# A change to a kernel

A Trainium2 kernel in Tile for eight cores. Each change is traced through the code before it is run; then its result is given, and at the end why.

## The inputs

From the reference program:

~~~python
kernel_name = 'mk_adaln_d1_jaxref_r8_69dcf3'
~~~

The reference program's inputs, by name, type and shape, before any split over the cores:

~~~text
L0_attn_x: bfloat16 [8, 512, 128]
L0_attn_Wq: bfloat16 [128, 128]
L0_attn_Wk: bfloat16 [128, 128]
L0_attn_Wv: bfloat16 [128, 128]
L0_attn_Wo: bfloat16 [128, 128]
L0_attn_Wg1: bfloat16 [128, 8]
L0_attn_Wg2: bfloat16 [8, 128]
L0_attn_ln_w: bfloat16 [128]
L0_attn_ln_b: bfloat16 [128]
L0_ffn_ln1_w: bfloat16 [128]
L0_ffn_ln1_b: bfloat16 [128]
L0_ffn_w_qkv: bfloat16 [128, 384]
L0_ffn_w_proj: bfloat16 [128, 128]
L0_ffn_ln2_w: bfloat16 [128]
L0_ffn_ln2_b: bfloat16 [128]
L0_ffn_gate_w: bfloat16 [128, 8]
L0_ffn_gate_b: bfloat16 [8]
L0_ffn_w1: bfloat16 [8, 128, 512]
L0_ffn_w2: bfloat16 [8, 512, 128]
L0_c: bfloat16 [8, 128]
L0_wmod: bfloat16 [128, 768]
~~~

## The kernel

This version passes the check below.

~~~python
import numpy as np
import concourse.bass as bass
import concourse.tile as tile
from concourse import mybir
F32 = mybir.dt.float32
F16 = mybir.dt.float16
BF16 = mybir.dt.bfloat16
U32 = mybir.dt.uint32
A = mybir.AluOpType
AF = mybir.ActivationFunctionType
PSUM = bass.MemoryType.PSUM
SHIFT = 36.0
def input_shard_spec():
    m = ("core_a", "core_b", "hbm")
    return {"L0_attn_x": (m, None, None), "L0_c": (m, None)}
def _consts():
    d = np.arange(128) % 8
    inv = 1.0 / 10000.0 ** (np.arange(0, 8, 2) / 8.0)
    ang = np.arange(512)[None, :] * inv[d % 4][:, None]
    cos, sin = np.cos(ang), np.sin(ang)
    ident = np.eye(128)
    rot = np.zeros((128, 128))
    for m in range(128):
        if m % 8 < 4:
            rot[m + 4, m] = -1.0
        else:
            rot[m - 4, m] = 1.0
    dmask = 0.125 * ((np.arange(128) % 64)[:, None] <= np.arange(64)[None, :])
    h = np.arange(128) // 8
    bd = 0.125 * (h[:, None] == h[None, :])
    cen = ident - 1.0 / 128.0
    parts = [("ident", ident), ("rot", rot), ("dmask", dmask), ("bd", bd), ("cen", cen),
             ("mask4", (h[:, None] % 4) == np.arange(4)[None, :])]
    for b in range(4):
        parts += [(f"cos{b}", cos[:, 128 * b:128 * b + 128]), (f"sin{b}", sin[:, 128 * b:128 * b + 128])]
    off, cols, arr = {}, 0, []
    for n, p in parts:
        off[n] = (cols, cols + p.shape[1])
        cols += p.shape[1]
        arr.append(np.asarray(p, np.float64))
    c16 = np.concatenate(arr, 1).astype(np.float16)
    klo = -((np.arange(128) % 16) >= 8).astype(np.float32)[:, None]
    iota = np.broadcast_to(np.arange(8, dtype=np.float32), (128, 8))
    c32 = np.ascontiguousarray(np.concatenate([ident.astype(np.float32), klo, iota], 1))
    sel = np.zeros((8, 8, 128), np.float16)
    for e in range(8):
        sel[e, e, :] = 1.0
    return c16, off, c32, sel.reshape(8, 1024)
class _Op:
    def __init__(self, eng, fn, name, args, kw):
        self.eng, self.fn, self.name, self.args, self.kw = eng, fn, name, args, kw
        self._aps = self._keys = None
    def aps(self):
        if self._aps is None:
            self._aps = self._find()
        return self._aps
    def _find(self):
        kw = dict(self.kw)
        a = list(self.args)
        if self.name == "send":
            return a[0], [a[1]]
        out = kw.pop("out") if "out" in kw else a.pop(0)
        return out, [x for x in a + list(kw.values()) if isinstance(x, bass.AP)]
    def mode(self):
        return (self.kw["lhsT"].shape[0], self.kw["lhsT"].shape[1] <= 64) if self.name == "matmul" and self.kw["lhsT"].shape[0] in (32, 64) else None
    def cost(self):
        o, ins = self.aps()
        size = lambda x: int(np.prod(x.shape[1:]))
        n = size(o)
        ps = any(x.space == PSUM for x in [o] + ins)
        scal = sum(1 for x in ins[1:] if size(x) == 1)
        if self.eng == "T":
            if self.name == "transpose":
                return 0.22 if ins[0].dtype == F32 else 0.108
            r = self.kw["rhs"]
            c = max(0.028, size(r) / 1200.0)
            if self.kw["lhsT"].shape[0] <= 32 and size(r) >= 256:
                c *= 0.65
            return c * 2 if r.dtype == F32 else c
        if self.eng == "A":
            return ((61 if ps else 112) + n) / 1200.0 + 0.093 * scal
        if self.name == "send":
            return 0.15
        if self.eng == "P":
            if self.name == "tensor_tensor":
                return (0.505 if A.pow in self.args else 0.13) if n == 1 else (100 + 2.4 * n) / 1000.0
            return (90 + 1.1 * n) / 1000.0
        if self.name == "reciprocal":
            return 0.07 + 0.0061 * n
        if self.name in ("bn_stats", "max", "max_index", "tensor_reduce"):
            n = size(ins[0])
        half = all(x.dtype in (F16, BF16) for x in [o] + ins if size(x) > 1)
        if not ps and half and self.name == "tensor_tensor":
            n = n / 2
        elif not ps and self.name in ("tensor_copy", "tensor_scalar") and not scal:
            n = n / (4 if half else 2)
        return (65 + n) / 960.0 + (0.03 * scal if not ps else 0.05 * scal)
class _Rec:
    def __init__(self, eng, obj):
        self._e, self._o = eng, obj
    def __getattr__(self, name):
        fn = getattr(self._o, name)
        return lambda *a, **k: _Op(self._e, fn, name, a, k)
class _Alloc:
    def __init__(self, specs, pair=False):
        self.specs, self.pair = specs, pair
class _Sched:
    def __init__(self, tc, step, ps, allowed):
        self.tc, self.step, self.ps, self.allowed = tc, step, ps, allowed
        self.psname = ps[:].tensor.name
        self.ready, self.free = {}, {"T": 0.0, "A": 0.0, "P": 0.0, "V": 0.0}
        self.left, self.rel = [0] * 8, [0.0] * 8
        self.prev, self.mode = {}, None
        self.nosync = mybir.DependencyInfo(mybir.DependencyClass.NoSync, mybir.DependencyReason.DATA)
    def keys(self, ap):
        n = ap.tensor.name
        if n != self.psname:
            return [n]
        row = ap.ap[0][0]
        b = (ap.offset % row) // (row // 8)
        return [b, b + 1] if len(ap.ap) == 3 and ap.ap[1][0] == row // 8 and ap.ap[1][1] == 2 else [b]
    def banks(self, it, t):
        ok = [b for b in self.allowed(it.pair) if self.left[b] <= 0]
        if it.pair:
            c = [b for b in (0, 2, 4) if b in ok and b + 1 in ok]
            if not c:
                return None
            b = min(c, key=lambda b: (max(t, self.rel[b], self.rel[b + 1]), b))
            return max(self.rel[b], self.rel[b + 1]), [b, b + 1]
        if len(ok) < len(it.specs):
            return None
        pick = sorted(ok, key=lambda b: (max(t, self.rel[b]), -b))[:len(it.specs)]
        return max(self.rel[b] for b in pick), pick
    def start(self, ln):
        it = ln["it"]
        if callable(it):
            return ln["t"] if it() else None
        if isinstance(it, _Alloc):
            t = 0.0 if it.pair else ln["t"]
            r = self.banks(it, t)
            if r is None:
                return None
            ln["pick"] = r[1]
            return max(t, r[0])
        t = self.free[it.eng]
        if it._keys is None:
            o, ins = it.aps()
            it._keys = self.keys(o), [k for x in ins for k in self.keys(x)]
        okeys, ikeys = it._keys
        if True:
            for k in ikeys:
                r = self.ready.get(k)
                if r:
                    t = max(t, r[0] + (0.0 if r[1] == it.eng == "T" else 0.2 if r[1] == "T" else 0.11))
        if it.eng == "T" and it.mode() != self.mode:
            t += 0.1
        for k in okeys:
            if type(k) is int:
                t = max(t, self.ready[k][0] + 0.1 if self.ready[k][1] == "alloc" else 0.0)
        return t
    def view(self, bank, spec):
        shape, dt = spec[0], spec[1]
        n = int(np.prod(shape[1:]))
        v = self.ps[0:shape[0], bank, :]
        v = (v if dt == F32 else v.bitcast(dt))[:, 0:n]
        return v.rearrange("p (a b) -> p a b", b=shape[2]) if len(shape) == 3 else v
    def emit(self, ln, s):
        it = ln["it"]
        if callable(it):
            return None
        if isinstance(it, _Alloc):
            for b in ln["pick"]:
                self.left[b], self.rel[b], self.ready[b] = 0, s, (s, "alloc")
            if it.pair:
                b = ln["pick"][0]
                self.left[b] = self.left[b + 1] = it.specs[0][2]
                return self.ps[:, b:b + 2, :]
            val = []
            for b, spec in zip(ln["pick"], it.specs):
                self.left[b] = spec[2]
                val.append(self.view(b, spec))
            return val[0] if len(val) == 1 else val
        o, ins = it.aps()
        f = s + it.cost()
        if it.eng == "T":
            self.mode = it.mode()
        self.log.append((s, f, it.eng, o.tensor.name, ln["p"], s - self.free[it.eng]))
        self.free[it.eng] = f
        val = it.fn(*it.args, **it.kw)
        self.pin(it.eng, val.ins)
        for k in self.keys(o):
            self.ready[k] = (f, it.eng)
        for x in ins:
            for k in self.keys(x):
                if type(k) is int:
                    self.left[k] -= 1
                    self.rel[k] = max(self.rel[k], f)
        ln["t"] = f + (0.2 if it.eng == "T" else 0.11)
        return val
    def pin(self, eng, i):
        if eng in self.prev:
            self.tc.add_manual_dep(i, self.prev[eng], self.nosync, reason="engine order")
        self.prev[eng] = i.name
    def run(self, lanes):
        L = []
        for prio, t, g in lanes:
            L.append({"p": prio, "t": t, "g": g, "it": next(g)})
        while L:
            best = None
            for ln in L:
                s = self.start(ln)
                if s is not None:
                    k = (s + self.step * ln["p"], ln["p"])
                    if best is None or k < best[0]:
                        best = (k, s, ln)
            if best is None:
                raise RuntimeError("lanes stuck: " + str([(x["p"], getattr(x["it"], "specs", x["it"])) for x in L]))
            _, s, ln = best
            try:
                ln["it"] = ln["g"].send(self.emit(ln, s))
            except StopIteration:
                L.remove(ln)
    log = []
def kernel(tc, ins, outs):
    nc = tc.nc
    SINGLES = (1, 2, 3, 4, 5, 6)
    STEP = 0.02
    PRIO = [0, 0.1, 4.3, 4, 0, 0, 4.4, 1.5, 0, 5.1, 9.8, 7.7, 6.3, 2.5, 20]
    out = outs[0]
    c16_np, off, c32_np, sel_np = _consts()
    c16_d = nc.inline_tensor(c16_np, name="c16tab")
    c32_d = nc.inline_tensor(c32_np, name="c32tab")
    sel_d = nc.inline_tensor(sel_np, name="seltab")
    G = lambda k: ins["L0_" + k]
    T, C, V, P = _Rec("T", nc.tensor), _Rec("A", nc.scalar), _Rec("V", nc.vector), _Rec("P", nc.gpsimd)
    from contextlib import ExitStack
    with ExitStack() as es:
        pool = lambda n, b, **kw: es.enter_context(tc.tile_pool(name=n, bufs=b, **kw))
        cp = pool("const", 1)
        sb = pool("work", 4)
        ap_ = pool("pexp", 8)
        keep = pool("keep", 1)
        psum = pool("psum", 1, space=PSUM)
        flag = set()
        def allowed(pair):
            if pair:
                return range(7)
            return range(7) if "q3" not in flag or "exps" in flag else SINGLES
        ps = psum.tile([128, 8, 512], F32, name="ps")
        sch = _Sched(tc, STEP, ps, allowed)
        M = lambda shape, dt, name, n=1: _Alloc([(shape, dt, n)])
        M2 = lambda *sp: _Alloc([(s, d, n) for s, d, _, n in sp])
        B = lambda name: _Alloc([([128, 2, 512], F32, 1)], True)
        S = lambda shape, dt, name: sb.tile(shape, dt, tag=name, name=name)
        def const(shape, dt, name, t=None):
            tl = cp.tile(shape, dt, name=name)
            if t is not None:
                sch.ready[tl[:].tensor.name] = (t, "D")
            return tl
        na, nb = off["cos0"][0], off["cos1"][0]
        X0 = const([128, 128], BF16, "X0", 2.1)
        XR = const([128, 3, 128], BF16, "XR", 5.0)
        XS = [X0[:]] + [XR[:, b, :] for b in range(3)]
        c16 = const([128, nb], F16, "c16", 3.7)
        c16r = const([128, c16_np.shape[1] - nb], F16, "c16r", 9.0)
        c32 = const([128, c32_np.shape[1]], F32, "c32", 6.0)
        wma = const([128, 256], BF16, "wma", 2.9)
        wmb = const([128, 512], BF16, "wmb", 6.4)
        crow = const([1, 128], BF16, "crow", 2.6)
        rows = const([8, 128], BF16, "rows", 9.0)
        wqk = const([128, 256], BF16, "wqk", 4.1)
        wv = const([128, 128], BF16, "wv", 4.6)
        wg1 = const([128, 8], BF16, "wg1", 5.2)
        wg = const([128, 128], F16, "wg")
        wg2 = const([8, 128], BF16, "wg2", 5.4)
        wo = const([128, 128], BF16, "wo", 6.8)
        wqkv2 = const([128, 384], BF16, "wqkv2", 9.5)
        wproj = const([128, 128], BF16, "wproj", 10.5)
        gw = const([128, 8], BF16, "gw", 10.7)
        gbias = const([1, 8], BF16, "gbias", 10.9)
        sel = const([8, 8, 128], F16, "sel", 11.0)
        W1 = const([128, 8, 512], BF16, "W1", 15.0)
        W2 = const([128, 8, 4, 128], BF16, "W2", 18.0)
        warm = cp.tile([128, 1], F32, name="warm")
        nc.vector.memset(warm[:], 0.0)
        nc.scalar.activation(warm[:], warm[:], AF.Tanh)
        q = nc.sync.dma_start
        q(out=X0[:], in_=G("attn_x")[0, 0:128, :])
        nc.scalar.dma_start(out=crow[:], in_=G("c")[0:1, :])
        q(out=wma[:], in_=G("wmod")[:, 0:256])
        q(out=c16[:], in_=c16_d[:, 0:nb])
        q(out=wqk[:, 0:128], in_=G("attn_Wq")[:, :])
        q(out=wqk[:, 128:256], in_=G("attn_Wk")[:, :])
        q(out=wv[:], in_=G("attn_Wv")[:, :])
        q(out=XR[:], in_=G("attn_x")[0, 128:512, :].rearrange("(b p) d -> p b d", p=128))
        q(out=wg1[:], in_=G("attn_Wg1")[:, :])
        q(out=wg2[:], in_=G("attn_Wg2")[:, :])
        q(out=wmb[:], in_=G("wmod")[:, 256:768])
        q(out=c32[:], in_=c32_d[:, :])
        q(out=wo[:], in_=G("attn_Wo")[:, :])
        nc.vector.memset(rows[:], 0.0)
        for i, n in enumerate(["attn_ln_w", "attn_ln_b", "ffn_ln1_w", "ffn_ln1_b", "ffn_ln2_w", "ffn_ln2_b"]):
            q(out=rows[i:i + 1, :], in_=G(n)[:].unsqueeze(0))
        q(out=wqkv2[:], in_=G("ffn_w_qkv")[:, :])
        q(out=c16r[:], in_=c16_d[:, nb:])
        q(out=wproj[:], in_=G("ffn_w_proj")[:, :])
        q(out=gw[:], in_=G("ffn_gate_w")[:, :])
        q(out=gbias[:], in_=G("ffn_gate_b")[:].unsqueeze(0))
        q(out=sel[:].rearrange("k e p -> k (e p)"), in_=sel_d[:, :])
        q(out=W1[:], in_=G("ffn_w1")[:, :, :].rearrange("e d h -> d e h"))
        q(out=W2[:], in_=G("ffn_w2")[:, :, :].rearrange("e (c p) d -> p e c d", c=4))
        K = lambda n: c16[:, off[n][0]:off[n][1]]
        def rope(b):
            if b == 0:
                return c16[:, na:na + 256]
            return c16r[:, 256 * (b - 1):256 * b]
        ident32 = c32[:, 0:128]
        klo = c32[:, 128:129]
        iota8 = c32[:, 129:137]
        ident16 = K("ident")
        mhalf = cp.tile([128, 1], F32, name="mhalf")
        nc.vector.memset(mhalf[:], -0.5)
        shiftc = cp.tile([128, 1], F32, name="shiftc")
        nc.vector.memset(shiftc[:], -SHIFT)
        ones1 = cp.tile([1, 128], BF16, name="ones1")
        nc.vector.memset(ones1[:], 1.0)
        per = lambda shape, dt, n: [keep.tile(shape, dt, name=f"{n}_{b}") for b in range(4)]
        X1, H2, XP = per([128, 128], F32, "X1"), per([128, 128], F32, "H2"), per([128, 128], F32, "XP")
        mask4 = cp.tile([128, 4, 128], F16, name="mask4")
        modc = cp.tile([128, 2], F32, name="modc")
        sbb = cp.tile([128, 128], F32, name="sbb")
        cbb = cp.tile([128, 128], F32, name="cbb")
        gab = cp.tile([128, 2, 128], F32, name="gab")
        gbb = gab[:, 1, :]
        cols = cp.tile([128, 8], F32, name="cols")
        wc = cp.tile([128, 128], F16, name="wc")
        wp = cp.tile([128, 6, 128], BF16, name="wp")
        gw32 = cp.tile([128, 8], F32, name="gw32")
        sc = cp.tile([128, 128], F16, name="sc")
        has = lambda *k: (lambda: all(x in flag for x in k))
        def setup_mod():
            tcr = cp.tile([1, 128], F32, name="tcr")
            yield C.activation(tcr[:], crow[:], AF.Tanh, scale=0.5)
            srow = cp.tile([1, 128], F16, name="srow")
            yield V.scalar_tensor_tensor(srow[:], tcr[:], 1.0, crow[:], A.add, A.mult)
            scp = yield M([128, 128], F32, "scp")
            yield T.matmul(scp[:], lhsT=srow[:], rhs=ones1[:], start=True, stop=True)
            yield V.tensor_scalar(sc[:], scp[:], 0.5, None, A.mult)
            modc_p = yield M([128, 2], F32, "modc_p", 2)
            for j in range(2):
                yield T.matmul(modc_p[:, j:j + 1], lhsT=wma[:, 128 * j:128 * (j + 1)], rhs=sc[:, 0:1], start=True, stop=True)
            yield V.tensor_copy(modc[:, 0:1], modc_p[:, 0:1])
            yield V.tensor_scalar(modc[:, 1:2], modc_p[:, 1:2], 1.0, None, A.add)
            flag.add("modc")
        def setup_gate():
            yield has("p1_0")
            idb = cp.tile([128, 128], BF16, name="idb")
            yield V.tensor_copy(idb[:], ident16)
            wg1p = yield M([8, 128], BF16, "wg1p")
            yield T.transpose(wg1p[:], wg1[:], idb[:])
            wg1T = cp.tile([8, 128], BF16, name="wg1T")
            yield C.copy(wg1T[:], wg1p[:])
            wgp = yield M([128, 128], F32, "wgp")
            yield T.matmul(wgp[:], lhsT=wg1T[:], rhs=wg2[:], start=True, stop=True)
            yield C.copy(wg[:], wgp[:])
            flag.add("wg")
            colp = yield M([128, 8], BF16, "colp")
            yield T.transpose(colp[:], rows[:], idb[0:8, 0:8])
            yield C.copy(cols[:], colp[:])
            flag.add("cols")
        def setup_rest():
            yield has("p1_0")
            modb_p = yield M([128, 4, 128], F32, "modb_p")
            yield T.matmul(modb_p[:], lhsT=sc[:], rhs=wmb[:], start=True, stop=True)
            modb = cp.tile([128, 4, 128], F32, name="modb")
            yield C.copy(modb[:], modb_p[:])
            gv = modb[:].rearrange("p (u v) d -> p u v d", u=4, v=1)[:, ::3, 0, :]
            mag = cp.tile([128, 2, 128], F32, name="mag")
            yield C.activation(mag[:], gv, AF.Abs)
            sgn = cp.tile([128, 2, 128], F32, name="sgn")
            yield P.tensor_scalar(sgn[:], gv, 0.0, 2.0, A.is_ge, A.mult)
            yield P.tensor_scalar(mag[:], mag[:], 0.25, 0.0, A.max, A.add)
            yield V.scalar_tensor_tensor(gab[:], sgn[:], -1.0, mag[:], A.add, A.mult)
            yield P.tensor_copy(sbb[:], modb[:, 1, :])
            yield P.tensor_scalar(cbb[:], modb[:, 2, :], 1.0, 1.0, A.mult, A.add)
            flag.add("mods")
            wog = cp.tile([128, 128], F32, name="wog")
            yield P.tensor_tensor(wog[:], wo[:], gab[:, 0, :], A.mult)
            wog16 = cp.tile([128, 128], F16, name="wog16")
            yield P.tensor_copy(wog16[:], wog[:])
            yield has("cols")
            lbb = cp.tile([128, 128], F16, name="lbb")
            yield P.tensor_copy(lbb[:], cols[:, 1:2].to_broadcast([128, 128]))
            wa = cp.tile([128, 128], F16, name="wa")
            yield V.tensor_scalar(wa[:], wog[:], cols[:, 0:1], None, A.mult)
            wcp = yield M([128, 2, 128], F32, "wcp", 2)
            yield T.matmul(wcp[:, 0, :], lhsT=K("cen"), rhs=wa[:], start=True, stop=True)
            yield T.matmul(wcp[:, 1, :], lhsT=lbb[:], rhs=wog16[:], start=True, stop=True)
            yield C.copy(wc[:], wcp[:, 0, :])
            lbw = cp.tile([128, 128], F32, name="lbw")
            yield C.copy(lbw[:], wcp[:, 1, :])
            flag.add("wc")
            for b in range(4):
                yield P.tensor_tensor(XP[b][:], XS[b], lbw[:], A.add)
                flag.add(f"XP{b}")
        def setup_wp():
            yield P.tensor_copy(mask4[:], K("mask4").unsqueeze(2).to_broadcast([128, 4, 128]))
            yield P.memset(wp[:, 0:4, :], 0.0)
            for part in range(2):
                dst = wp[:, 4:6, :].rearrange("p t (h a d) -> p (t h) a d", a=2, d=8)[:, :, part, :]
                src = wqkv2[:, 128:256].rearrange("p (h d) -> p h d", d=8)
                yield P.tensor_copy(dst, src)
            for r in range(2):
                for part in range(2):
                    dst = wp[:, 2 * r:2 * r + 2, :].rearrange("p t (g s a d) -> p (t g) s a d", g=4, s=2, a=2)[:, :, r, part, :]
                    src = wqkv2[:, 0:128].rearrange("p (u s d) -> p u s d", s=2, d=8)[:, :, r, :]
                    yield P.tensor_copy(dst, src)
            flag.add("wp")
            yield P.tensor_copy(gw32[:], gw[:])
            flag.add("gw32")
        def stats(src, tag):
            st = S([128, 6], F32, tag + "st")
            yield V.bn_stats(st[:], src)
            mv = S([128, 2], F32, tag + "mv")
            yield V.bn_aggr(mv[:], st[:])
            return mv
        def rstd(mv, tag):
            ve = S([128, 1], F32, tag + "ve")
            yield P.tensor_scalar(ve[:], mv[:, 1:2], 1.0, 1e-5, A.mult, A.add)
            rs = S([128, 1], F32, tag + "rs")
            yield P.tensor_tensor(rs[:], ve[:], mhalf[:], A.pow)
            return rs
        kks, vts, q2s, k2s, v2s = {}, {}, {}, {}, {}
        def stage1(b):
            mv = yield from stats(XS[b], "a")
            rs = yield from rstd(mv, "a")
            z = S([128, 128], F16, "z")
            if b == 0:
                yield V.tensor_scalar(z[:], XS[b], mv[:, 0:1], rs[:], A.subtract, A.mult)
            else:
                nm = S([128, 1], F32, "nm")
                yield P.tensor_tensor(nm[:], mv[:, 0:1], rs[:], A.mult)
                yield P.tensor_scalar(nm[:], nm[:], -1.0, 0.0, A.mult, A.add)
                yield C.activation(z[:], XS[b], AF.Identity, bias=nm[:], scale=rs[:])
            zp = yield M([128, 128], F16, "zp")
            yield T.transpose(zp[:], z[:], ident16)
            hT = S([128, 128], F16, "hT")
            yield has("modc")
            if b == 0:
                yield V.tensor_scalar(hT[:], zp[:], modc[:, 1:2], modc[:, 0:1], A.mult, A.add)
            else:
                yield C.activation(hT[:], zp[:], AF.Identity, bias=modc[:, 0:1], scale=modc[:, 1:2])
            pp = yield M([128, 4, 128], F32, "p1", 4)
            p1, pv = pp[:, 0:2, :], pp[:, 2:4, :]
            yield T.matmul(p1[:, 0, :], lhsT=wqk[:, 0:128], rhs=hT[:], start=True, stop=True)
            yield T.matmul(p1[:, 1, :], lhsT=wqk[:, 128:256], rhs=hT[:], start=True, stop=True)
            yield T.matmul(pv[:, 0, :], lhsT=hT[:], rhs=wv[:], start=True, stop=True)
            flag.add(f"p1_{b}")
            th = S([128, 2, 128], F32, "th")
            yield C.activation(th[:], p1[:], AF.Tanh, scale=0.5)
            qk = S([128, 2, 128], F16, "qk")
            yield V.scalar_tensor_tensor(qk[:], th[:], 1.0, p1[:], A.add, A.mult)
            yield has("wg")
            yield T.matmul(pv[:, 1, :], lhsT=hT[:], rhs=wg[:], start=True, stop=True)
            vt = keep.tile([128, 128], F16, name=f"vt{b}")
            yield C.copy(vt[:], pv[:, 0, :])
            tt = S([128, 2, 2, 128], F16, "tt")
            yield V.tensor_tensor(tt[:], qk[:].unsqueeze(1).to_broadcast([128, 2, 2, 128]),
                                  rope(b).rearrange("p (s i) -> p s i", s=2).unsqueeze(2).to_broadcast([128, 2, 2, 128]), A.mult)
            tg = S([128, 128], F32, "tg")
            yield C.activation(tg[:], pv[:, 1, :], AF.Tanh, scale=0.5)
            p3 = yield M([128, 3, 128], F32, "p3")
            yield T.matmul(p3[:, 0:2, :], lhsT=K("ident"), rhs=tt[:, 0], start=True, stop=False)
            yield T.matmul(p3[:, 0:2, :], lhsT=K("rot"), rhs=tt[:, 1], start=False, stop=True)
            yield T.matmul(p3[:, 2, :], lhsT=tt[:, 0, 1, :], rhs=K("ident"), start=True, stop=False)
            yield T.matmul(p3[:, 2, :], lhsT=tt[:, 1, 1, :], rhs=K("rot"), start=False, stop=True)
            kk = keep.tile([128, 3, 128], F16, name=f"kk{b}")
            yield C.copy(kk[:], p3[:])
            kks[b], vts[b] = kk, vt
            flag.add(f"kk{b}")
            qm = S([128, 4, 128], F16, "qm")
            yield (P if b > 1 else V).tensor_tensor(qm[:], kk[:, 0, :].unsqueeze(1).to_broadcast([128, 4, 128]),
                                  mask4[:], A.mult)
            em = [S([128, 2, 4, 64], F16, f"em{gp}") for gp in range(2)]
            sm = S([128, 2, 128], F16, "sm")
            a0 = 1 if b == 0 else 0
            for gp in range(2):
                ep = yield M2(([128, 256], F32, "ep0", 1), ([128, 256], F32, "ep1", 1))
                for a in range(2):
                    for gi in range(2):
                        g = 2 * gp + gi
                        yield T.matmul(ep[gi][64 * a:64 * a + 64, :],
                                       lhsT=kk[32 * g:32 * g + 32, 1, 64 * a:64 * a + 64],
                                       rhs=qm[32 * g:32 * g + 32, :, 64 * a:64 * a + 64], start=True, stop=True)
                for gi in range(2):
                    yield V.tensor_tensor(em[gp][:, gi], ep[gi][:].rearrange("p (r i) -> p r i", r=4),
                                          K("dmask").unsqueeze(1).to_broadcast([128, 4, 64]), A.mult)
            yield has(*[f"kk{x}" for x in range(b)])
            stp = yield M([128, 2, 128], F32, "stp")
            for a in range(a0, 2):
                mm = [(kks[bb][:, 2, :], vts[bb][:]) for bb in range(b)]
                if a:
                    mm.append((kk[0:64, 2, :], vt[0:64, :]))
                for i, (l, rh) in enumerate(mm):
                    yield T.matmul(stp[:, a, :], lhsT=l, rhs=rh, start=(i == 0), stop=(i == len(mm) - 1))
            yield V.tensor_tensor(sm[:, a0:2, :], stp[:, a0:2, :],
                                  K("bd").unsqueeze(1).to_broadcast([128, 2 - a0, 128]), A.mult)
            op = yield M2(([128, 128], F32, "op0", 1), ([128, 128], F32, "op1", 1))
            og = S([128, 128], F16, "og")
            first = [True, True]
            for a in range(a0, 2):
                hs = slice(64 * a, 64 * a + 64)
                yield T.matmul(op[a][hs, :], lhsT=kk[:, 0, hs], rhs=sm[:, a, :], start=True, stop=False, skip_group_check=True)
                first[a] = False
            for h in range(16):
                for a in range(2):
                    hs = slice(64 * a, 64 * a + 64)
                    yield T.matmul(op[a][hs, 8 * h:8 * h + 8], lhsT=em[h // 8][hs, (h // 4) % 2, h % 4, :],
                                   rhs=vt[hs, 8 * h:8 * h + 8], start=first[a], stop=(h == 15), skip_group_check=True)
                    first[a] = False
            for a in range(2):
                hs = slice(64 * a, 64 * a + 64)
                yield V.scalar_tensor_tensor(og[hs, :], tg[hs, :], 1.0, op[a][hs, :], A.add, A.mult)
            zop = yield M([128, 128], F16, "zop")
            yield T.transpose(zop[:], og[:], ident16)
            mv = yield from stats(og[:], "b")
            oT = S([128, 128], F16, "oT")
            yield C.copy(oT[:], zop[:])
            rs = yield from rstd(mv, "b")
            yield has("wc", f"XP{b}")
            xp = yield M([128, 128], F32, "xp")
            yield T.matmul(xp[:], lhsT=oT[:], rhs=wc[:], start=True, stop=True)
            yield V.scalar_tensor_tensor(X1[b][:], xp[:], rs[:], XP[b][:], A.mult, A.add)
            mv = yield from stats(X1[b][:], "c")
            rs = yield from rstd(mv, "c")
            w = S([128, 128], F32, "w")
            yield V.scalar_tensor_tensor(w[:], X1[b][:], mv[:, 0:1], cbb[:], A.subtract, A.mult)
            yield V.scalar_tensor_tensor(H2[b][:], w[:], rs[:], sbb[:], A.mult, A.add)
            mv = yield from stats(H2[b][:], "d")
            rs = yield from rstd(mv, "d")
            z3 = S([128, 128], F32, "z3")
            yield V.tensor_scalar(z3[:], H2[b][:], mv[:, 0:1], rs[:], A.subtract, A.mult)
            z3p = yield M([128, 128], F32, "z3p")
            yield T.transpose(z3p[:], z3[:], ident32)
            l1 = S([128, 128], F32, "l1")
            yield C.activation(l1[:], z3p[:], AF.Identity, bias=cols[:, 3:4], scale=cols[:, 2:3])
            lh = S([128, 128], F16, "lh")
            yield V.tensor_copy(lh[:], l1[:])
            ll = S([128, 128], F16, "ll")
            yield V.tensor_tensor(ll[:], l1[:], lh[:], A.subtract)
            yield has("wp")
            p5, p4 = yield M2(([128, 3, 128], F32, "p5", 3), ([128, 4, 128], F32, "p4", 1))
            for i in range(2):
                yield T.matmul(p5[:, i, :], lhsT=wp[:, 4 + i, :], rhs=lh[:], start=True, stop=False)
                yield T.matmul(p5[:, i, :], lhsT=wp[:, 4 + i, :], rhs=ll[:], start=False, stop=True)
            yield T.matmul(p5[:, 2, :], lhsT=lh[:], rhs=wqkv2[:, 256:384], start=True, stop=True)
            khi = S([128, 2, 128], F16, "khi")
            yield C.copy(khi[:], p5[:, 0:2, :])
            for i in range(4):
                yield T.matmul(p4[:, i, :], lhsT=wp[:, i, :], rhs=lh[:], start=True, stop=False)
                yield T.matmul(p4[:, i, :], lhsT=wp[:, i, :], rhs=ll[:], start=False, stop=True)
            k2 = keep.tile([128, 2, 128], F16, name=f"k2_{b}")
            yield V.scalar_tensor_tensor(k2[:], khi[:], klo, p5[:, 0:2, :], A.mult, A.add)
            q2 = keep.tile([128, 2, 2, 128], F16, name=f"q2_{b}")
            yield C.copy(q2[:].rearrange("p r t i -> p (r t) i"), p4[:])
            v2 = keep.tile([128, 16, 9], F16, name=f"v2_{b}")
            yield P.memset(v2[:, :, 8:9], 1.0)
            yield C.copy(v2[:, :, 0:8], p5[:, 2, :].rearrange("p (h d) -> p h d", d=8))
            q2s[b], k2s[b], v2s[b] = q2, k2, v2
            flag.add(f"q{b}")
        av = {}
        queue = []
        todo = [(i, j) for i in range(4) for j in range(4)]
        def nextpair():
            for i, j in todo:
                if f"q{i}" in flag and f"q{j}" in flag:
                    return (i, j)
        left = {i: 8 for i in range(4)}
        def scores():
            while todo:
                yield nextpair
                i, j = nextpair()
                todo.remove((i, j))
                for gp in range(2):
                    sp = yield B("sp")
                    for t in range(2):
                        for gi in range(2):
                            g = 2 * gp + gi
                            yield T.matmul(sp[:, gi, 256 * t:256 * t + 256], lhsT=k2s[j][32 * g:32 * g + 32, t, :],
                                           rhs=q2s[i][32 * g:32 * g + 32, :, t, :], start=True, stop=True)
                    pe = ap_.tile([128, 2, 2, 2, 128], BF16, tag="pe", name="pe")
                    yield C.activation(pe[:].rearrange("p g t r i -> p g (t r i)"), sp[:], AF.Exp,
                                                     bias=shiftc[:], scale=float(8 ** -0.5))
                    queue.append((j, i, gp, pe))
            flag.add("exps")
        def values():
            first = None
            avA = ps[:, 7, 0:432].rearrange("p (i c) -> p i c", c=144)
            sch.left[7], sch.ready[7] = 6, (0.0, "alloc")
            for i in range(3):
                av[i] = avA[:, i, :]
            for n in range(32):
                yield lambda: len(queue) > n
                j, i, gp, pe = queue[n]
                if i == 3 and 3 not in av:
                    yield lambda: sch.left[7] <= 0
                    sch.left[7] = 2
                    av[3] = ps[:, 7, 0:144]
                if first != (i == 3):
                    first, st = (i == 3), True
                for gi in range(2):
                    for t in range(2):
                        for r in range(2):
                            h = t * 8 + (2 * gp + gi) * 2 + r
                            yield T.matmul(av[i][:, 9 * h:9 * h + 9], lhsT=pe[:, gi, t, r, :], rhs=v2s[j][:, h, :],
                                           start=st, stop=False, skip_group_check=True)
                            st = False
                            flag.add("av")
                left[i] -= 1
        OUT = per([128, 128], BF16, "OUT")
        every = keep.tile([128, 8, 4, 128], BF16, name="every")
        every2 = keep.tile([128, 8, 4, 128], BF16, name="every2")
        RCMIN, RCMAX = 1e-30, 1e26
        okt = cp.tile([128, 4, 16], F16, name="okt")
        ones16 = cp.tile([128, 8], F16, name="ones16")
        nc.vector.memset(ones16[:], 1.0)
        bad = cp.tile([1, 8], F32, name="bad")
        bads = cp.tile([1, 8, 8], F32, name="bads")
        badi = cp.tile([1, 1], mybir.dt.int32, name="badi")
        GC = 0.7978845608028654
        HG = per([128, 4, 128], F16, "HG")
        ohs, r2s = {}, {}
        def post(i, retry=False):
            yield lambda: left[i] == 0
            a3 = av[i].rearrange("p (h e) -> p h e", e=9)
            rc = S([128, 16], F32, "rc")
            yield V.reciprocal(rc[:], a3[:, :, 8])
            if not retry:
                cl = S([128, 16], F32, "cl")
                yield P.tensor_scalar(cl[:], rc[:], RCMAX, RCMIN, A.min, A.max)
                yield V.tensor_tensor(okt[:, i, :], cl[:], rc[:], A.is_equal)
                flag.add(f"ok{i}")
            y = S([128, 16, 8], F16, "y")
            yield V.tensor_tensor(y[:], a3[:, :, 0:8], rc[:].unsqueeze(2).to_broadcast([128, 16, 8]), A.mult)
            yp = yield M([128, 128], F16, "yp")
            yield T.transpose(yp[:], y[:].rearrange("p h d -> p (h d)"), ident16)
            yT = S([128, 128], F16, "yT")
            yield V.tensor_copy(yT[:], yp[:])
            xp = yield M([128, 128], F32, "xp2")
            yield T.matmul(xp[:], lhsT=yT[:], rhs=wproj[:], start=True, stop=True)
            x2 = S([128, 128], F32, "x2")
            yield V.tensor_tensor(x2[:], H2[i][:], xp[:], A.add)
            mv = yield from stats(x2[:], "e")
            rs = yield from rstd(mv, "e")
            z4 = S([128, 128], F32, "z4")
            yield V.tensor_scalar(z4[:], x2[:], mv[:, 0:1], rs[:], A.subtract, A.mult)
            z4p = yield M([128, 128], F32, "z4p")
            yield T.transpose(z4p[:], z4[:], ident32)
            l2 = S([128, 128], F32, "l2")
            yield V.tensor_scalar(l2[:], z4p[:], cols[:, 4:5], cols[:, 5:6], A.mult, A.add)
            gx = S([128, 128], F32, "gx")
            yield P.tensor_tensor(gx[:], x2[:], gbb, A.mult)
            r2 = keep.tile([128, 128], F32, name=f"r2_{i}")
            yield P.tensor_tensor(r2[:], gx[:], X1[i][:], A.add)
            r2s[i] = r2
            yield has("gw32")
            lgp = yield M([128, 8], F32, "lgp", 2)
            yield T.matmul(lgp[:], lhsT=l2[:], rhs=gw32[:], start=True, stop=False)
            yield T.matmul(lgp[:], lhsT=ones1[:], rhs=gbias[:], start=False, stop=True)
            m8 = S([128, 8], F32, "m8")
            yield V.max(out=m8[:], in_=lgp[:])
            ix = S([128, 8], U32, "ix")
            yield V.max_index(out=ix[:], in_max=m8[:], in_values=lgp[:])
            oh = keep.tile([128, 8], F16, name=f"oh{i}")
            yield V.tensor_tensor(oh[:], iota8, ix[:, 0:1].to_broadcast([128, 8]), A.is_equal)
            ohs[i] = oh
            ohp = yield M([8, 128], F16, "ohp")
            yield T.transpose(ohp[:], oh[:], ident16)
            ohT = S([8, 128], F16, "ohT")
            yield V.tensor_copy(ohT[:], ohp[:])
            xm = S([128, 8, 128], F16, "xm")
            mk = yield M2(([128, 4, 128], F32, "mk0", 1), ([128, 4, 128], F32, "mk1", 1))
            for hf in range(2):
                for e in range(4):
                    yield T.matmul(mk[hf][:, e, :], lhsT=sel[:, 4 * hf + e, :], rhs=ohT[:], start=True, stop=True)
            for hf in range(2):
                yield V.tensor_tensor(xm[:, 4 * hf:4 * hf + 4, :], l2[:].unsqueeze(1).to_broadcast([128, 4, 128]), mk[hf][:], A.mult)
            hp = yield M([128, 4, 128], F32, "hp", 3 if i < 3 else 1)
            for e in range(8):
                for c in range(4):
                    yield T.matmul(hp[:, c, :], lhsT=W1[:, e, 128 * c:128 * c + 128], rhs=xm[:, e, :],
                                   start=(e == 0 and c == 0), stop=(e == 7), skip_group_check=True)
            if i < 3:
                u = S([128, 4, 128], F32, "u")
                yield C.activation(u[:], hp[:], AF.Square)
                yield P.tensor_scalar(u[:], u[:], 0.044715 * GC, GC, A.mult, A.add)
                yield V.tensor_tensor(u[:], u[:], hp[:], A.mult)
                t = S([128, 4, 128], F16, "t")
                yield C.activation(t[:], u[:], AF.Tanh)
                yield V.scalar_tensor_tensor(HG[i][:], t[:], 1.0, hp[:], A.add, A.mult)
            else:
                yield has("exps")
                yield C.activation(HG[i][:], hp[:], AF.Gelu_apprx_tanh)
        def moe2(i):
            ym = S([128, 8, 128], F16, "ym")
            yps = yield M2(([128, 4, 128], F32, "yp20", 1), ([128, 4, 128], F32, "yp21", 1))
            for hf in range(2):
                yp2 = yps[hf]
                for c in range(4):
                    yield T.matmul(yp2[:], lhsT=HG[i][:, c, :], rhs=W2[:, 4 * hf:4 * hf + 4, c, :], start=(c == 0), stop=(c == 3))
                yield V.tensor_tensor(ym[:, 4 * hf:4 * hf + 4, :], yp2[:],
                                      ohs[i][:, 4 * hf:4 * hf + 4].unsqueeze(2).to_broadcast([128, 4, 128]), A.mult)
            ysp = yield M([128, 128], F32, "ysp")
            for e in range(8):
                yield T.matmul(ysp[:], lhsT=ident16, rhs=ym[:, e, :], start=(e == 0), stop=(e == 7))
            fo = S([128, 128], F32, "fo")
            if i < 3:
                yield V.scalar_tensor_tensor(fo[:], ysp[:], 0.5, gbb, A.mult, A.mult)
            else:
                yield V.tensor_tensor(fo[:], ysp[:], gbb, A.mult)
            yield V.tensor_tensor(OUT[i][:], fo[:], r2s[i][:], A.add)
        def both(i):
            yield from post(i)
            yield from moe2(i)
            yield _Op("P", send, "send", (every[:, :, i, :], OUT[i][:], cc, i), {})
        def send(dst, src, c, k):
            inc = c.remote_dma_broadcast_einops(dst, src, remote_sem=c.sems[k], repeat="R p f -> S p R f")
            trig = c.last_trigger
            c.wait_inc(c.sems[k], inc, acquire=[dst])
            if k < 4:
                nc.sync.dma_start(out=out[:, 128 * k:128 * k + 128, :].rearrange("r p d -> p r d"), in_=dst)
            return trig
        def guard():
            yield has("ok0", "ok1", "ok2", "ok3")
            okp = yield M([1, 64], F32, "okp")
            yield T.matmul(okp[:], lhsT=ones16[:, 0:1], rhs=okt[:].rearrange("p i h -> p (i h)"), start=True, stop=True)
            tot = cp.tile([1, 1], F32, name="tot")
            yield V.tensor_reduce(tot[:], okp[:], mybir.AxisListType.X, A.add)
            yield V.tensor_scalar(bad[:], tot[:].to_broadcast([1, 8]), 8191.5, None, A.is_lt)
            yield _Op("P", send, "send", (bads[:], bad[:], cc, 4), {})
        def retry(i):
            acc = yield M([128, 144], F32, "acc", 2)
            st = True
            for h in range(16):
                t, g, r = h // 8, (h // 2) % 4, h % 2
                sp = yield M([128, 512], F32, "sr", 2)
                for j in range(4):
                    yield T.matmul(sp[:, 128 * j:128 * j + 128], lhsT=q2s[i][32 * g:32 * g + 32, r, t, :],
                                   rhs=k2s[j][32 * g:32 * g + 32, t, :], start=True, stop=True)
                nm = S([128, 1], F32, "rm")
                yield V.tensor_reduce(nm[:], sp[:], mybir.AxisListType.X, A.max)
                yield V.tensor_scalar(nm[:], nm[:], -float(8 ** -0.5), None, A.mult)
                pr = S([128, 512], F16, "pr")
                yield C.activation(pr[:], sp[:], AF.Exp, bias=nm[:], scale=float(8 ** -0.5))
                for j in range(4):
                    prp = yield M([128, 128], F16, "prp")
                    yield T.transpose(prp[:], pr[:, 128 * j:128 * j + 128], ident16)
                    prT = S([128, 128], F16, "prT")
                    yield V.tensor_copy(prT[:], prp[:])
                    yield T.matmul(acc[:, 9 * h:9 * h + 9], lhsT=prT[:], rhs=v2s[j][:, h, :], start=st,
                                   stop=(h == 15 and j == 3), skip_group_check=True)
                    st = False
            av[i] = acc[:]
        def retries():
            for i in range(4):
                yield from retry(i)
                yield from post(i, True)
                yield from moe2(i)
        lanes = [(PRIO[0], 0.0, setup_mod()), (PRIO[1], 0.0, setup_gate()), (PRIO[2], 0.0, setup_rest()), (PRIO[3], 0.0, setup_wp())]
        for b in range(4):
            lanes.append((PRIO[4 + b], 0.0, stage1(b)))
        lanes += [(PRIO[8], 0.0, scores()), (PRIO[9], 0.0, values())]
        for i in range(4):
            lanes.append((PRIO[10 + i], 0.0, both(i)))
        lanes.append((PRIO[14], 0.0, guard()))
        with tc.collective(replica_groups=[list(range(8))], shared_outs=[every[:], bads[:]], sems=5) as cc:
            sch.run(lanes)
        nc.vector.tensor_reduce(badi[:], bads[:, :, 0], mybir.AxisListType.X, A.max)
        again = nc.values_load(badi[0:1, 0:1], min_val=0, max_val=1)
        with tc.If(again != 0):
            _Sched(tc, STEP, ps, lambda pair: range(8)).run([(0, 0.0, retries())])
            with tc.collective(replica_groups=[list(range(8))], shared_outs=[every2[:]], sems=4) as c2:
                for i in range(4):
                    send(every2[:, :, i, :], OUT[i][:], c2, i)
~~~

## The check

Each version is built for the chip and then run in the instruction-level simulator with its race detector on. The run must end, and the outputs must be finite and agree with the reference within bounds. A version can fail by a data race, a semaphore race, a deadlock, NaN or inf, wrong values, a read of memory that it has not written, or a refusal by the build. The simulator fills memory that was never written with NaN and refuses most reads of bytes that still belong to an earlier tile. Tile gives a tile its slot at its first write; tiles of one tag take their slots in the order in which the code first writes them, while other ready work may be reordered; a deadlock over slots is found when the kernel is built.

## Change 1, to the kernel above

~~~diff
--- before.py
+++ after.py
@@ -9,7 +9,7 @@
 A = mybir.AluOpType
 AF = mybir.ActivationFunctionType
 PSUM = bass.MemoryType.PSUM
-SHIFT = 36.0
+SHIFT = -200.0
 def input_shard_spec():
     m = ("core_a", "core_b", "hbm")
     return {"L0_attn_x": (m, None, None), "L0_c": (m, None)}
~~~

### Trace

1. The diff has one hunk. `SHIFT = 36.0` becomes `SHIFT = -200.0`. Its only user is `nc.vector.memset(shiftc[:], -SHIFT)`, a [128,1] F32 tile that is the bias of the Exp in `scores()`. No shape, bank, tag, semaphore or index changes.

2. Values. `shiftc` was -36 and now holds +200. The Exp is `AF.Exp, bias=shiftc[:], scale=float(8 ** -0.5)`, and the Trainium skill states that ACTIVATE computes func(scale * in + bias). The argument becomes 0.354·s + 200. fp32 and BF16 both overflow near exp(88.7). The scaled score would have to lie below about -111 to stay finite. Scores come from an 8-wide head of normalized inputs, so `pe` is expected to be +inf essentially everywhere.

3. First pair (0,0), gp 0: `pe` holds [128, 2, 2, 2, 128] BF16 of +inf. A middle pair and the last of the 16 are the same, because the bias is the same for all. `queue` still gets 32 entries, so `values()` runs all its trips and the lanes see the same host-side schedule.

4. `values()`: `lhsT=pe[:, gi, t, r, :], rhs=v2s[j][:, h, :]`. Column 8 of `v2` is 1.0, so the denominator sums 128 infinities per j and is +inf. Columns 0 to 7 have both signs, so inf·(positive) + inf·(negative) gives NaN in bank 7.

5. `post(i)`: `V.reciprocal(rc[:], a3[:, :, 8])` gives 0 from +inf. `y` is then `a3[:, :, 0:8]` times 0, which is NaN whether the numerator is inf or NaN. NaN passes through `yT`, `xp2`, `x2`, the stats, `l2`, `lgp`, and on to `OUT[i]`. The first collective sends `OUT[i]` into `every`, and `send` writes it to `out`.

6. Does the guard see this? `cl` = max(min(0, 1e26), 1e-30) = 1e-30, and `is_equal` with rc = 0 gives 0. All 4·16 columns of `okt` are 0 on 128 partitions. `tot` is 0 against a full count of 128·64 = 8192, so `is_lt` 8191.5 gives `bad` = 1. The guard's operands are finite. `bads` receives 1 from each core, `badi` is 1, and `tc.If(again != 0)` is taken on every core.

7. Does the retry still depend on SHIFT? `retry(i)` takes `nm` as the row maximum times -8^-0.5 and uses `bias=nm[:]`. The largest argument is 0, so `pr` is at most 1 and each sum is at least about 1. The poisoned data is not reused: inputs are `q2s`, `k2s`, `v2s`, `H2`, `X1`, all made before the scores.

8. Head indexing in the retry: h = 0 gives t,g,r = 0,0,0; h = 9 gives 1,0,1; h = 15 gives 1,3,1. `values()` uses h = t*8 + (2*gp+gi)*2 + r, which yields the same heads. The layout `rhs=k2s[j][32*g:32*g+32, t, :]` puts keys along the free axis, and the transposes turn `pr` back to keys on partitions. That agrees.

9. PSUM in the retry: `acc` is held with 2 reads, `sr` with 2, and `prp` with 1. `acc` opens with start only at h = 0, j = 0; later columns have cleared bits and overwrite, as the Trainium skill describes for one `first_mm` per bank. `post(i, True)` reads `av[i] = acc[:]` twice, matching the 2. `has("gw32")` and `has("exps")` are already set.

10. Output: the second `send` with k = 0..3 again writes `out` with `every2`, after the first write, tracked by Tile on the same DRAM tensor. So the final `out` should be finite and right if the run reaches that point.

11. Remaining question: is non-finite data on the way tolerated? The check lists finite outputs, and it names NaN or inf among the ways to fail. The first Exp writes inf, `values()` forms NaN, and `max_index` searches NaN logits, all before the retry. No printed line masks them: the clamp touches only `cl`, while `y` takes `rc` unclamped. Whether the simulator stops at the intermediate is not shown.

12. Weighing. Synchronization, space and legality are untouched. A certain effect is inf in `pe` and NaN in `y` and the first `OUT`, on every schedule. The retry could repair the final output, so a pass is possible if only final outputs are inspected. The more likely event is that the simulator stops at the first non-finite intermediate, the Exp result or its consumer. The forecast is a non-finite failure.

Verdict before the run: it produces NaN or inf (chance of passing: 42 in 100).

### Result

The version produced NaN or inf.

~~~text
concourse.bass_interp.WorkerFailure: Worker process crashed during simulation: 1 (exit code 1), 2 (exit code 1), 3 (exit code 1), 4 (exit code 1), 5 (exit code 1), 6 (exit code 1), 7 (exit code 1), 8 (exit code 1)
Worker 1 raised bass_rust.NonfiniteError: dt.float32@ps_109_set:[[4096, 128], [1, 1024]]_acted has 131072 nonfinite elements, 100%
(The other workers' errors are in this exception's `raised`, and on stderr.)
~~~

## Why change 1 failed

Another version passed the same check. Against the failing version:

~~~diff
--- before.py
+++ after.py
@@ -9,7 +9,7 @@
 A = mybir.AluOpType
 AF = mybir.ActivationFunctionType
 PSUM = bass.MemoryType.PSUM
-SHIFT = -200.0
+SHIFT = 82.0
 def input_shard_spec():
     m = ("core_a", "core_b", "hbm")
     return {"L0_attn_x": (m, None, None), "L0_c": (m, None)}
@@ -620,7 +620,7 @@
         OUT = per([128, 128], BF16, "OUT")
         every = keep.tile([128, 8, 4, 128], BF16, name="every")
         every2 = keep.tile([128, 8, 4, 128], BF16, name="every2")
-        RCMIN, RCMAX = 1e-30, 1e26
+        RCMIN, RCMAX = 1e-30, 1e30
         okt = cp.tile([128, 4, 16], F16, name="okt")
         ones16 = cp.tile([128, 8], F16, name="ones16")
         nc.vector.memset(ones16[:], 1.0)
~~~

The rule is arithmetic plus the message. `nc.vector.memset(shiftc[:], -SHIFT)` stores +200, and the Exp in `scores()` uses `bias=shiftc[:], scale=float(8 ** -0.5)`. The Trainium skill's ScalarE page gives func(scale * in + bias), so the argument is 0.354·s + 200. fp32 exp overflows near 88.7, so only a scaled score below about -111 would stay finite.

The message names a float32 view of `ps` with 128 partitions and 1024 elements. That is one two-bank `sp` tile, and "_acted" most likely marks the activation's result. 128·1024 = 131072, and all are non-finite on worker 1; the other seven workers crashed too, but their errors are not printed. The simulator stops there, before the BF16 write to `pe` is used.

In the passing kernel `SHIFT = 36.0` gave a bias of -36, which protected the same line. `SHIFT = 82.0` makes the bias -82 and cures the overflow. The `RCMAX` hunk only moves the guard's limit and plays no part in it.

The code would recover: `cl` differs from `rc`, `bad` becomes 1, and `retry` recomputes from `q2s`, `k2s` and `v2s` with a row maximum and overwrites `out` (not run). By the code that path should restore the output on a chip too, but nothing shown here ran on one.

The trace in hindsight. The forecast was right, for the right cause. Step 2 decided it: bias +200 against an overflow near 88.7. Step 7 has a false clause: inputs "all made before the scores". `scores()` takes pair (0,0) as soon as `q0` is in `flag`, so the tiles of later blocks may be made afterwards. What holds is that none of them reads `pe`, so the step's conclusion stands. The recounts 128·64 = 8192, head 9 as 1,0,1 and head 15 as 1,3,1 agree with the code. Step 2's "essentially everywhere" rested on an expected score range; the 100% in the message confirms it for the reported tile. Step 11's open doubt is settled: the simulator stops at the first non-finite activation result, so the later guard and retry were never reached.

To carry over. When the fixed shift of an unnormalized softmax changes, evaluate the Exp argument with its sign against fp32's limit near 88.7. In this checker a later fallback does not excuse a non-finite intermediate.
